# A change to a kernel

A Trainium2 kernel in Tile for eight cores. Each change is traced through the code before it is run; then its result is given, and at the end why.

## The inputs

From the reference program:

~~~python
kernel_name = 'mk_decoder_preln_d1_seqx_r4_fae1e5'
~~~

The reference program's inputs, by name, type and shape, before any split over the cores:

~~~text
x: bfloat16 [2, 1024, 256]
ctx_768: bfloat16 [2, 154, 192]
L0_attn_Wq: bfloat16 [256, 256]
L0_attn_bq: bfloat16 [256]
L0_attn_Wk: bfloat16 [256, 256]
L0_attn_bk: bfloat16 [256]
L0_attn_Wv: bfloat16 [256, 256]
L0_attn_bv: bfloat16 [256]
L0_attn_Wo: bfloat16 [256, 256]
L0_attn_bo: bfloat16 [256]
L0_xattn_w_q: bfloat16 [256, 1024]
L0_xattn_w_k: bfloat16 [192, 1024]
L0_xattn_w_v: bfloat16 [192, 1024]
L0_xattn_w_o: bfloat16 [1024, 256]
L0_xattn_b_o: bfloat16 [256]
L0_ffn_w_router: bfloat16 [16, 256]
L0_ffn_gate_up_proj: bfloat16 [16, 256, 1024]
L0_ffn_down_proj: bfloat16 [16, 512, 256]
L0_ffn_w_gate: bfloat16 [512, 256]
L0_ffn_w_up: bfloat16 [512, 256]
L0_ffn_w_down: bfloat16 [256, 512]
~~~

## The kernel

This version passes the check below.

~~~python
import concourse.bass as bass
import concourse.tile as tile
from concourse import mybir
from concourse.libnrt import PhysicalAddress, logical_to_physical_core_id
from concourse.kernels.custom_comms.operand import get_peer_info
ACT = mybir.ActivationFunctionType
ALU = mybir.AluOpType
AX = mybir.AxisListType
F32, F16, BF = mybir.dt.float32, mybir.dt.float16, mybir.dt.bfloat16
C = 64
def input_shard_spec():
    return {"x": ("core_a", None, None), "ctx_768": ("core_a", None, None)}
def kernel(tc, ins, outs):
    nc = tc.nc
    from contextlib import ExitStack
    with ExitStack() as es:
        body(nc, tc, ins, outs[0], es)
def body(nc, tc, ins, out, es):
    V, S, G, T, SP = nc.vector, nc.scalar, nc.gpsimd, nc.tensor, nc.sync
    cst = es.enter_context(tc.sbuf_pool(name="cst", bufs=1))
    wk = es.enter_context(tc.sbuf_pool(name="wk", bufs=2))
    ps = es.enter_context(tc.psum_pool(name="ps", bufs=2))
    front_cm = tc.sbuf_pool(name="front", bufs=1)
    front = front_cm.__enter__()
    NE_ = 9
    n_ = [0]
    def sb(shape, dt, name):
        return cst.tile(shape, dt, name=name)
    def fr(shape, dt, name):
        return front.tile(shape, dt, name=name)
    def tmp(shape, dt, tag, bufs=2):
        n_[0] += 1
        return wk.tile(shape, dt, name=f"{tag}_{n_[0]}", tag=tag, bufs=bufs)
    def ftmp(shape, dt, tag, bufs=2):
        n_[0] += 1
        return front.tile(shape, dt, name=f"{tag}_{n_[0]}", tag=tag, bufs=bufs)
    def psS(shape=(128, 1024), dt=F32):
        n_[0] += 1
        return ps.tile(list(shape), dt, name=f"S{n_[0]}", tag="S", bufs=2)
    def psM(shape=(128, 512), dt=F32):
        n_[0] += 1
        return ps.tile(list(shape), dt, name=f"M{n_[0]}", tag="M", bufs=2)
    def psA(shape=(128, 512), dt=F32):
        n_[0] += 1
        return ps.tile(list(shape), dt, name=f"A{n_[0]}", tag="A", bufs=2)
    x = ins["x"][0]
    x_all = fr([128, 8, 256], BF, "x_all")
    xq = fr([128, 2, 256], BF, "xq")
    xqv = x.rearrange("(t p j) d -> j p t d", p=128, j=4)
    def load_x(i, n):
        SP.dma_start(out=x_all[:, i:i + n, :], in_=x[128 * i:128 * (i + n)].rearrange("(t p) d -> p t d", p=128))
    jv = S.partition_id() % 4
    load_x(0, 1)
    S.dma_start(out=xq[:, 0, :], in_=xqv[bass.ds(jv, 1), :, 0, :].rearrange("a p d -> (a p) d"))
    load_x(1, 2)
    load_x(3, 1)
    S.dma_start(out=xq[:, 1, :], in_=xqv[bass.ds(jv, 1), :, 1, :].rearrange("a p d -> (a p) d"))
    def loadw(name, rows, cols, nm, eng=None, al=None):
        k = rows // 128
        w = (al or sb)([128, k, cols], BF, nm)
        (eng or SP).dma_start(out=w[:], in_=ins[name].rearrange("(k p) n -> p k n", p=128))
        return w
    Wk_ = loadw("L0_attn_Wk", 256, 256, "Wk_", S, al=fr)
    Wq_ = loadw("L0_attn_Wq", 256, 256, "Wq_", S, al=fr)
    bq = fr([128, 2], BF, "bq")
    SP.dma_start(out=bq[:], in_=ins["L0_attn_bq"].rearrange("(t p) -> p t", p=128), allow_slow_non_contiguous=True)
    bv = fr([128, 2], BF, "bv")
    SP.dma_start(out=bv[:], in_=ins["L0_attn_bv"].rearrange("(t p) -> p t", p=128), allow_slow_non_contiguous=True)
    ctx = ins["ctx_768"][0]
    cx0 = fr([128, 192], BF, "cx0")
    cx1 = fr([128, 192], BF, "cx1")
    SP.dma_start(out=cx0[:], in_=ctx[0:128, :])
    SP.dma_start(out=cx1[0:26, :], in_=ctx[128:154, :])
    wk2 = fr([128, 2, 1024], BF, "wk2")
    wv2 = fr([128, 2, 1024], BF, "wv2")
    def load_w2(w, nm):
        SP.dma_start(out=w[:, 0, :], in_=ins[nm][0:128, :])
        SP.dma_start(out=w[0:64, 1, :], in_=ins[nm][128:192, :])
    load_w2(wk2, "L0_xattn_w_k")
    load_x(4, 2)
    load_x(6, 2)
    Wv_ = loadw("L0_attn_Wv", 256, 256, "Wv_", S, al=fr)
    load_w2(wv2, "L0_xattn_w_v")
    def ones_select(shape, dt, name, sels):
        t = sb(shape, dt, name)
        G.memset(t[:], 1.0)
        for pat, base, cm, op in sels:
            G.affine_select(out=t[:], in_=t[:], pattern=pat, compare_op=op, fill=0.0, base=base, channel_multiplier=cm)
        return t
    idh = ones_select([128, 128], F16, "idh", [([[1, 128]], 0, -1, ALU.is_equal)])
    mhalf = sb([128, 2], F32, "mhalf")
    G.memset(mhalf[:], -0.5)
    dum = sb([128, 1], F32, "dum")
    S.activation(dum[:], mhalf[:, 0:1], ACT.Exp)
    idb = ones_select([128, 128], BF, "idb", [([[1, 128]], 0, -1, ALU.is_equal)])
    hm = ones_select([128, 8, 32], F16, "hm", [([[-16, 8], [0, 32]], 0, 1, ALU.is_ge),
                                               ([[16, 8], [0, 32]], 15, -1, ALU.is_ge)])
    wide = sb([128, 33, 4], BF, "wide")
    G.memset(wide[:], 1.0)
    G.affine_select(out=wide[:], in_=wide[:], pattern=[[4, 33], [1, 4]], compare_op=ALU.is_ge, fill=0.0,
                    base=0, channel_multiplier=-1)
    for w in (wk2, wv2):
        G.memset(w[64:128, 1, :], 0.0)
    def ln_stats(xt, mv, dep=None):
        st = tmp([128, 6], F32, "st")
        i = V.bn_stats(out=st[:], in_=xt)
        if dep is not None:
            after(i, dep)
        V.bn_aggr(out=mv, in_=st[:])
    def rstd_of(var, n, tag):
        r = tmp([128, n], F32, tag + "r", 4)
        v = tmp([128, n], F32, tag + "v", 4)
        V.tensor_scalar(out=v[:], in0=var, scalar1=1e-5, scalar2=None, op0=ALU.add)
        G.tensor_tensor(out=r[:], in0=v[:], in1=mhalf[:, 0:n], op=ALU.pow)
        return r
    KZ = sb([128, 8, 2, 128], F16, "KZ")
    KRf = sb([128, 1280], F16, "KRf")
    KR = KRf[:, 0:1024].rearrange("p (g a n) -> p g a n", g=4, a=2)
    V2 = sb([128, 16, 65], F16, "V2")
    VR = sb([128, 4, 4, 65], F16, "VR")
    def prep_ctx():
        cT = fr([128, 2, 154], BF, "cT")
        G.memset(cT[64:128, 1, :], 0.0)
        pt = psM([128, 2, 256], BF)
        T.transpose(pt[:, 0, 0:128], cx0[:, 0:128], idb[:])
        T.transpose(pt[0:64, 1, 0:128], cx0[:, 128:192], idb[:])
        T.transpose(pt[:, 0, 128:154], cx1[0:26, 0:128], idb[0:26, 0:26])
        T.transpose(pt[0:64, 1, 128:154], cx1[0:26, 128:192], idb[0:26, 0:26])
        V.tensor_copy(cT[:, 0, :], pt[:, 0, 0:154])
        V.tensor_copy(cT[0:64, 1, :], pt[0:64, 1, 0:154])
        cT4 = fr([128, 2, 4, 32], BF, "cT4")
        G.memset(cT4[:], 0.0)
        for i in range(4):
            G.tensor_copy(cT4[:, :, i, 0:26], cT[:, :, 128:154])
        yield
        G.memset(KZ[:], 0.0)
        G.memset(KRf[:], 0.0)
        for g in range(4):
            pk = psM([128, 2, 256])
            for mm in range(2):
                m = 2 * g + mm
                for k in range(2):
                    mi = T.matmul(pk[:, mm, 0:154], lhsT=wk2[:, k, 128 * m:128 * m + 128], rhs=cT[:, k, :], start=k == 0, stop=k == 1)
                    after(mi, tr1)
            ks = ftmp([128, 2, 154], F16, "ks")
            V.tensor_copy(ks[:], pk[:, :, 0:154])
            for e in range(2):
                rows = slice(64 * e, 64 * e + 64)
                G.tensor_copy(KZ[rows, 2 * g:2 * g + 2, e, :], ks[rows, :, 0:128])
                b = 256 * g + 32 * e
                G.tensor_copy(KRf[rows, b:b + 384].rearrange("p (a n) -> p a n", a=2)[:, :, 0:26], ks[rows, :, 128:154])
            yield
        G.memset(VR[:], 0.0)
        G.memset(V2[:, :, 64:65], 1.0)
        for i in range(4):
            G.memset(VR[32 * i:32 * i + 26, :, i, 64:65], 1.0)
        for c in range(2):
            cs = slice(512 * c, 512 * c + 512)
            pv1 = psM([128, 512])
            for k in range(2):
                T.matmul(pv1[:], lhsT=cT[:, k, 0:128], rhs=wv2[:, k, cs], start=k == 0, stop=k == 1)
            V.tensor_copy(V2[:, 8 * c:8 * c + 8, 0:64], pv1[:].rearrange("p (h d) -> p h d", d=64))
            yield
            pv2 = psM([128, 512])
            for k in range(2):
                T.matmul(pv2[:], lhsT=cT4[:, k].rearrange("p a b -> p (a b)"), rhs=wv2[:, k, cs], start=k == 0, stop=k == 1)
            for i in range(4):
                rows = slice(32 * i, 32 * i + 32)
                V.tensor_copy(VR[rows, 2 * c:2 * c + 2, i, 0:64],
                              pv2[rows, :].rearrange("p (g i d) -> p g i d", g=2, i=4)[:, :, i, :])
            yield
    xnT = fr([128, 2, 1024], F16, "xnT")
    xqT = fr([128, 2, 256], F16, "xqT")
    KT = fr([128, 2, 1024], F16, "KT")
    QB = fr([128, 2, 8, 256], F16, "QB")
    Va = fr([128, 8, 16, 17], F16, "Va")
    bqf = sb([128, 2], F32, "bqf")
    def after(inst, dep):
        tc.add_manual_dep(inst.ins, dep.ins.name, mybir.DependencyInfo(
            mybir.DependencyClass.NoSync, mybir.DependencyReason.DATA), reason="order")
    def xt_of(i):
        return x_all[:, i, :] if i < 8 else xq[:, i - 8, :]
    def front_stats(grp, dep=None):
        m = tmp([128, 2, 2], F32, "mv", 5)
        for a, i in enumerate(grp):
            ln_stats(xt_of(i), m[:, a, :], dep)
        return m, rstd_of(m[:, :, 1], 2, "ln1")
    def front_xT(grp, mr, psf, cp):
        m, r = mr
        for a, i in enumerate(grp):
            xn = ftmp([128, 256], F16, "xn", 4)
            last = V.tensor_scalar(out=xn[:], in0=xt_of(i), scalar1=m[:, a, 0:1], scalar2=r[:, a:a + 1],
                                   op0=ALU.subtract, op1=ALU.mult)
            pt = psf([128, 2, 128], F16)
            for k in range(2):
                lastT = T.transpose(pt[:, k, :], xn[:, 128 * k:128 * k + 128], idh[:])
            cp(xnT[:, :, 128 * i:128 * i + 128] if i < 8 else xqT[:, :, 128 * (i - 8):128 * (i - 7)], pt[:])
        return last, lastT
    def kproj(i, n, psf):
        pk = psf([128, 2, 128 * n])
        for t in range(2):
            for k in range(2):
                T.matmul(pk[:, t, :], lhsT=Wk_[:, k, 128 * t:128 * t + 128], rhs=xnT[:, k, 128 * i:128 * (i + n)],
                         start=k == 0, stop=k == 1)
        V.tensor_copy(KT[:, :, 128 * i:128 * (i + n)], pk[:])
    def qproj(qt, psf):
        pq = psf([128, 2, 128])
        qT = ftmp([128, 2, 128], F16, "qT")
        for t in range(2):
            for k in range(2):
                T.matmul(pq[:, t, :], lhsT=Wq_[:, k, 128 * t:128 * t + 128], rhs=xqT[:, k, 128 * qt:128 * qt + 128],
                         start=k == 0, stop=k == 1)
            S.activation(qT[:, t, :], pq[:, t, :], ACT.Identity, bias=bqf[:, t:t + 1])
        for t in range(2):
            V.tensor_tensor(out=QB[:, t, :, 128 * qt:128 * qt + 128].rearrange("p i (a b) -> p i a b", b=32),
                            in0=qT[:, t, :].rearrange("p (a b) -> p a b", b=32).unsqueeze(1).to_broadcast([128, 8, 4, 32]),
                            in1=hm[:].unsqueeze(2).to_broadcast([128, 8, 4, 32]), op=ALU.mult)
    def vproj(i, psf):
        pv_ = psf([128, 256])
        for k in range(2):
            T.matmul(pv_[:], lhsT=xnT[:, k, 128 * i:128 * i + 128], rhs=Wv_[:, k, :], start=k == 0, stop=k == 1)
        V.tensor_copy(Va[:, i, :, 0:16], pv_[:].rearrange("p (h d) -> p h d", h=16))
    m0 = front_stats((0, 1))
    m1 = front_stats((8, 2))
    V.tensor_copy(bqf[:], bq[:])
    front_xT((0, 1), m0, psM, S.copy)
    ap1, tr1 = front_xT((8, 2), m1, psA, S.copy)
    qproj(0, psA)
    kproj(0, 1, psA)
    m2 = front_stats((3, 9), ap1)
    cmask = sb([128, 32], BF, "cmask")
    S.copy(cmask[:], wide[:, 0:32, bass.ds(jv, 1)].rearrange("p a b -> p (a b)"))
    G.memset(Va[:, :, :, 16:17], 1.0)
    def front_rest():
        kproj(1, 2, psM)
        yield
        vproj(0, psM)
        front_xT((3, 9), m2, psM, V.tensor_copy)
        m3 = front_stats((4, 5), ap1)
        yield
        vproj(1, psM)
        kproj(3, 1, psM)
        yield
        vproj(2, psM)
        m4 = front_stats((6, 7), ap1)
        yield
        vproj(3, psM)
        yield
        qproj(1, psM)
        front_xT((4, 5), m3, psM, V.tensor_copy)
        yield
        kproj(4, 2, psM)
        front_xT((6, 7), m4, psM, V.tensor_copy)
        yield
        kproj(6, 2, psM)
        yield
        for i in range(4, 8):
            vproj(i, psM)
            yield
    brow = sb([128, 2, 256], BF, "brow")
    G.memset(brow[:], 0.0)
    SP.dma_start(out=brow[0:1, 0, :], in_=ins["L0_attn_bo"].rearrange("(a n) -> a n", a=1))
    SP.dma_start(out=brow[0:1, 1, :], in_=ins["L0_xattn_b_o"].rearrange("(a n) -> a n", a=1))
    Wo_ = loadw("L0_attn_Wo", 256, 256, "Wo_")
    wq2 = loadw("L0_xattn_w_q", 256, 1024, "wq2")
    wo2 = loadw("L0_xattn_w_o", 1024, 256, "wo2")
    wrn = fr([16, 256], BF, "wrn")
    SP.dma_start(out=wrn[:], in_=ins["L0_ffn_w_router"][:, :])
    wgn = loadw("L0_ffn_w_gate", 512, 256, "wgn", al=fr)
    wun = loadw("L0_ffn_w_up", 512, 256, "wun", al=fr)
    wdn = loadw("L0_ffn_w_down", 256, 512, "wdn", al=fr)
    egu, edn = {}, {}
    def load_expert(e, al):
        egu[e] = al([128, 2, 1024], BF, f"egu{e}")
        edn[e] = al([128, 4, 256], BF, f"edn{e}")
        SP.dma_start(out=egu[e][:], in_=ins["L0_ffn_gate_up_proj"][e].rearrange("(k p) n -> p k n", p=128))
        SP.dma_start(out=edn[e][:], in_=ins["L0_ffn_down_proj"][e].rearrange("(k p) n -> p k n", p=128))
    for e in range(NE_):
        load_expert(e, sb)
    Pz = {}
    for o in (32, 64, 96):
        for r in range(2):
            Pz[o, r] = fr([128, 8, 128], BF, f"Pz{o}_{r}")
            G.memset(Pz[o, r][:, :, 0:o], 0.0)
    E0 = sb([128, 128], BF, "E0")
    G.memset(E0[:], 0.0)
    G.memset(E0[0:1, :], 1.0)
    def late_consts():
        U = ones_select([128, 128], BF, "U", [([[1, 128]], -1, -1, ALU.is_ge)])
        on128 = sb([128, 128], BF, "on128")
        G.memset(on128[:], 1.0)
        iota_s = sb([128, 1024], F16, "iota_s")
        G.iota(iota_s[:], [[1, 1024]], base=0, channel_multiplier=0, allow_small_or_imprecise_dtypes=True)
        pidx = sb([128, 8], F32, "pidx")
        G.iota(pidx[:], [[128, 8]], base=0, channel_multiplier=1, allow_small_or_imprecise_dtypes=True)
        return U, on128, iota_s, pidx
    def prep_res():
        bvb = fr([128, 2, 128], BF, "bvb")
        ib = V.tensor_copy(bvb[:], bv[:].unsqueeze(2).to_broadcast([128, 2, 128]))
        after(ib, ap1)
        pb = psM([128, 256])
        for t in range(2):
            T.matmul(pb[:], lhsT=bvb[:, t, :], rhs=Wo_[:, t, :], start=t == 0, stop=False)
        T.matmul(pb[:], lhsT=E0[:], rhs=brow[:, 0, :], start=False, stop=True)
        xr = sb([128, 2, 256], F32, "xr")
        for t in range(2):
            V.tensor_add(xr[:, t, :], xq[:, t, :], pb[:])
        return xr
    def prep_ffn():
        def tr(dst, srcs):
            pt = psA([128, len(srcs), 128], BF)
            for a, s in enumerate(srcs):
                T.transpose(pt[:, a, :], s, idb[:])
            V.tensor_copy(dst, pt[:])
        wgT = sb([128, 2, 512], BF, "wgT")
        wuT = sb([128, 2, 512], BF, "wuT")
        for wT, wn in ((wgT, wgn), (wuT, wun)):
            for k in range(2):
                tr(wT[:, k, :].rearrange("p (a b) -> p a b", a=4), [wn[:, a, 128 * k:128 * k + 128] for a in range(4)])
        wdT = sb([128, 4, 256], BF, "wdT")
        for k in range(2):
            tr(wdT[:, :, 128 * k:128 * k + 128], [wdn[:, k, 128 * a:128 * a + 128] for a in range(4)])
        return wgT, wuT, wdT
    def prep_router():
        wrT = sb([128, 2, 16], BF, "wrT")
        pt = psA([128, 2, 16], BF)
        for k in range(2):
            T.transpose(pt[:, k, :], wrn[:, 128 * k:128 * k + 128], idb[0:16, 0:16])
        S.copy(wrT[:], pt[:])
        return wrT
    pvps = [psA([128, 16, 17]) for _ in range(2)]
    x1 = sb([128, 2, 256], F32, "x1")
    nz = {32: 0, 64: 0, 96: 0}
    def scores(qt, kb, t):
        d = kb - 4 * qt
        o = max(0, 32 * d)
        s_ = psS([128, 8, 128])
        for a in range(0, 8, 4):
            T.matmul(s_[:, a:a + 4, o:], lhsT=KT[:, t, 128 * kb:128 * kb + 128],
                     rhs=QB[:, t, a:a + 4, 128 * qt + o:128 * qt + 128], start=True, stop=True)
        if o:
            P = Pz[o, nz[o] % 2]
            nz[o] += 1
        else:
            P = ftmp([128, 8, 128], BF, "P0", 3)
        S.activation(P[:, :, o:], s_[:, :, o:], ACT.Exp, scale=0.25)
        if d >= 0:
            V.tensor_tensor(out=P[:, :, o:o + 32], in0=P[:, :, o:o + 32],
                            in1=cmask[:].unsqueeze(1).to_broadcast([128, 8, 32]), op=ALU.mult)
        return P
    def pv(qt, kb, t, P):
        for h in range(8):
            T.matmul(pvps[qt][:, 8 * t + h, :], lhsT=P[:, h, :], rhs=Va[:, kb, 8 * t + h, :],
                     start=kb == 0 and t == 0 and h == 0, stop=kb == 4 * qt + 3 and t == 1 and h == 7, skip_group_check=True)
    def attention(units):
        prev = None
        for u in units:
            P = scores(*u)
            yield
            if prev:
                pv(*prev)
            prev = (*u, P)
        pv(*prev)
    def attn_out(qt):
        rl = tmp([128, 16, 1], F32, "rl")
        V.reciprocal(rl[:], pvps[qt][:, :, 16:17])
        y = tmp([128, 16, 16], F16, "y")
        V.tensor_mul(y[:], pvps[qt][:, :, 0:16], rl[:].to_broadcast([128, 16, 16]))
        yf = y[:].rearrange("p h d -> p (h d)")
        yield
        pt = psM([128, 2, 128], F16)
        for k in range(2):
            T.transpose(pt[:, k, :], yf[:, 128 * k:128 * k + 128], idh[:])
        yT = tmp([128, 2, 128], F16, "yT")
        V.tensor_copy(yT[:], pt[:])
        yield
        po = psM([128, 256])
        for k in range(2):
            T.matmul(po[:], lhsT=yT[:, k, :], rhs=Wo_[:, k, :], start=k == 0, stop=k == 1)
        V.tensor_add(x1[:, qt, :], xr[:, qt, :], po[:])
        yield
    x2 = sb([128, 2, 256], F32, "x2")
    def norm_T(src, tag):
        m_ = tmp([128, 2], F32, "mvq")
        ln_stats(src, m_[:])
        r = rstd_of(m_[:, 1:2], 1, "lnq")
        xn = tmp([128, 256], F16, tag)
        V.tensor_scalar(out=xn[:], in0=src, scalar1=m_[:, 0:1], scalar2=r[:], op0=ALU.subtract, op1=ALU.mult)
        yield
        pt = psM([128, 2, 128], F16)
        for k in range(2):
            T.transpose(pt[:, k, :], xn[:, 128 * k:128 * k + 128], idh[:])
        return xn, pt
    def cross(qt, alt):
        _, pt = yield from norm_T(x1[:, qt, :], "xn1")
        xT = tmp([128, 2, 128], F16, "xT")
        V.tensor_copy(xT[:], pt[:])
        yield
        q2 = tmp([128, 8, 128], F16, "q2")
        P2 = tmp([128, 16, 128], BF, "P2")
        PR = tmp([128, 4, 128], BF, "PR")
        for a in range(2):
            pq = psM([128, 4, 128])
            for m in range(4):
                for k in range(2):
                    T.matmul(pq[:, m, :], lhsT=wq2[:, k, 128 * (4 * a + m):128 * (4 * a + m) + 128], rhs=xT[:, k, :],
                             start=k == 0, stop=k == 1)
            for b in range(2):
                (alt if b else V.tensor_copy)(q2[:, 4 * a + 2 * b:4 * a + 2 * b + 2, :], pq[:, 2 * b:2 * b + 2, :])
            yield
        for half in range(2):
            s_ = psS([128, 8, 128])
            for a in range(8):
                h = 8 * half + a
                T.matmul(s_[:, a, :], lhsT=KZ[:, h // 2, h % 2, :], rhs=q2[:, h // 2, :], start=True, stop=True)
                if a % 4 == 3:
                    S.activation(P2[:, h - 3:h + 1, :], s_[:, a - 3:a + 1, :], ACT.Exp, scale=0.125)
            if half == 0:
                sr = psM([128, 4, 128])
                for g in range(4):
                    for mm in range(2):
                        T.matmul(sr[:, g, :], lhsT=KR[:, g, mm, :], rhs=q2[:, 2 * g + mm, :], start=mm == 0, stop=mm == 1)
                S.activation(PR[:], sr[:], ACT.Exp, scale=0.125)
            yield
        y = tmp([128, 16, 64], F16, "y2", 2)
        yf = y[:].rearrange("p h d -> p (h d)")
        yT = tmp([128, 8, 128], F16, "y2T", 2)
        rl = tmp([128, 16, 1], F32, "rl2")
        for g in range(4):
            o_ = psM([128, 4, 65])
            for i in range(4):
                T.matmul(o_[:, i, :], lhsT=P2[:, 4 * g + i, :], rhs=V2[:, 4 * g + i, :], start=i == 0, stop=False,
                         skip_group_check=True)
            T.matmul(o_[:].rearrange("p i d -> p (i d)"), lhsT=PR[:, g, :], rhs=VR[:, g].rearrange("p i d -> p (i d)"),
                     start=False, stop=True, skip_group_check=True)
            hs = slice(4 * g, 4 * g + 4)
            V.reciprocal(rl[:, hs, :], o_[:, :, 64:65])
            V.tensor_mul(y[:, hs, :], o_[:, :, 0:64], rl[:, hs, :].to_broadcast([128, 4, 64]))
            yield
            pt = psM([128, 2, 128], F16)
            for m in range(2):
                T.transpose(pt[:, m, :], yf[:, 128 * (2 * g + m):128 * (2 * g + m) + 128], idh[:])
            alt(yT[:, 2 * g:2 * g + 2, :], pt[:])
            yield
        po = psM([128, 256])
        for m in range(8):
            T.matmul(po[:], lhsT=yT[:, m, :], rhs=wo2[:, m, :], start=m == 0, stop=False)
        T.matmul(po[:], lhsT=E0[:], rhs=brow[:, 1, :], start=False, stop=True)
        V.tensor_add(x2[:, qt, :], x1[:, qt, :], po[:])
        if qt:
            S.activation(dum[:], rl[:, 15, :], ACT.Silu)
        yield
    xn2 = [None, None]
    x2T = sb([128, 2, 2, 128], F16, "x2T")
    oh = sb([128, 2, 16], BF, "oh")
    idx = sb([128, 2], F32, "idx")
    sc = sb([128, 2], F32, "sc")
    def route(qt):
        xn, pt = yield from norm_T(x2[:, qt, :], f"xn2{qt}")
        xn2[qt] = xn
        V.tensor_copy(x2T[:, :, qt, :], pt[:])
        lg = psM([128, 16])
        for k in range(2):
            T.matmul(lg[:], lhsT=x2T[:, k, qt, :], rhs=wrT[:, k, :], start=k == 0, stop=k == 1)
        ls = tmp([128, 16], F32, "ls")
        V.tensor_copy(ls[:], lg[:])
        m8 = tmp([128, 8], F32, "m8")
        V.max(out=m8[:], in_=ls[:])
        i8 = tmp([128, 8], mybir.dt.uint32, "i8")
        V.max_index(out=i8[:], in_max=m8[:], in_values=ls[:])
        V.tensor_copy(idx[:, qt:qt + 1], i8[:, 0:1])
        V.tensor_scalar(out=oh[:, qt, :], in0=iota_s[:, 0:16], scalar1=idx[:, qt:qt + 1], scalar2=None, op0=ALU.is_equal)
        th = tmp([128, 1], F32, "th")
        S.activation(th[:], m8[:, 0:1], ACT.Tanh, scale=0.5)
        V.tensor_scalar(out=sc[:, qt:qt + 1], in0=th[:], scalar1=0.5, scalar2=0.5, op0=ALU.mult, op1=ALU.add)
        yield
    def ltm(shape, dt, tag, bufs=2):
        n_[0] += 1
        return late.tile(shape, dt, name=f"{tag}_{n_[0]}", tag=tag, bufs=bufs)
    slot = sb([128, 2], F32, "slot")
    pos = sb([128, 2], F32, "pos")
    def dispatch():
        D = []
        sbc = psM([128, 256])
        for qt in range(2):
            pp = psM([128, 16])
            T.matmul(pp[:], lhsT=U[:], rhs=oh[:, qt, :], start=True, stop=qt == 0)
            if qt:
                T.matmul(pp[:], lhsT=on128[:], rhs=oh[:, 0, :], start=False, stop=True)
            jk = tmp([128, 16], F32, "jk")
            V.scalar_tensor_tensor(out=jk[:], in0=pp[:], scalar=1.0, in1=oh[:, qt, :], op0=ALU.mult, op1=ALU.mult,
                                   accum_out=pos[:, qt:qt + 1])
            V.scalar_tensor_tensor(out=slot[:, qt:qt + 1], in0=idx[:, qt:qt + 1], scalar=float(C), in1=pos[:, qt:qt + 1],
                                   op0=ALU.mult, op1=ALU.add)
            d = ltm([128, 1024], F16, "D")
            V.tensor_scalar(out=d[:], in0=iota_s[:], scalar1=slot[:, qt:qt + 1], scalar2=sc[:, qt:qt + 1],
                            op0=ALU.is_equal, op1=ALU.mult)
            D.append(d)
            sl = tmp([128, 128], F16, "sl")
            V.tensor_scalar(out=sl[:], in0=on128[:], scalar1=slot[:, qt:qt + 1], scalar2=None, op0=ALU.mult)
            T.matmul(sbc[:, 128 * qt:128 * qt + 128], lhsT=sl[:], rhs=idh[:], start=True, stop=True)
        sbs = tmp([128, 256], F16, "sbs")
        V.tensor_copy(sbs[:], sbc[:])
        for k in range(2):
            px = psS()
            for c in range(2):
                for qt in range(2):
                    T.matmul(px[:, 512 * c:512 * c + 512], lhsT=xn2[qt][:, 128 * k:128 * k + 128],
                             rhs=D[qt][:, 512 * c:512 * c + 512], start=qt == 0, stop=qt == 1)
            for c in range(2):
                (V.tensor_copy if c else S.copy)(Xd[:, k, 512 * c:512 * c + 512], px[:, 512 * c:512 * c + 512])
        for j in range(8):
            V.tensor_scalar(out=DT[:, j, :], in0=sbs[:], scalar1=pidx[:, j:j + 1], scalar2=None, op0=ALU.is_equal)
    oacc = []
    def shared():
        for qt in range(2):
            oacc.append(psA([128, 256]))
        pg = psS([128, 4, 256])
        pu = psS([128, 4, 256])
        for p_, w in ((pg, wgT), (pu, wuT)):
            for f in range(4):
                for k in range(2):
                    T.matmul(p_[:, f, :], lhsT=w[:, k, 128 * f:128 * f + 128],
                             rhs=x2T[:, k].rearrange("p a b -> p (a b)"), start=k == 0, stop=k == 1)
        sg = ltm([128, 4, 256], BF, "sg")
        S.activation(sg[:], pg[:], ACT.Silu)
        hT = ltm([128, 4, 256], BF, "hT")
        V.tensor_mul(hT[:], sg[:], pu[:])
        for qt in range(2):
            for f in range(4):
                T.matmul(oacc[qt][:], lhsT=hT[:, f, 128 * qt:128 * qt + 128], rhs=wdT[:, f, :], start=f == 0, stop=False,
                         skip_group_check=True)
    def experts():
        for pr in range(8):
            gu = psS([128, 2, 8, C])
            hs = ltm([128, 2, 4, C], BF, "hs")
            for a in range(2):
                e = 2 * pr + a
                for m in range(8):
                    for k in range(2):
                        T.matmul(gu[:, a, m, :], lhsT=egu[e][:, k, 128 * m:128 * m + 128], rhs=Xd[:, k, C * e:C * e + C],
                                 start=k == 0, stop=k == 1)
            sg = ltm([128, 2, 4, C], BF, "sge")
            S.activation(sg[:], gu[:, :, 0:4, :], ACT.Silu)
            V.tensor_mul(hs[:], sg[:], gu[:, :, 4:8, :])
            py = psM([128, 256])
            for f in range(4):
                for a in range(2):
                    T.matmul(py[64 * a:64 * a + 64, :], lhsT=hs[:, a, f, :], rhs=edn[2 * pr + a][:, f, :],
                             start=f == 0, stop=f == 3)
            ys = ltm([128, 256], F16 if False else BF, "ys")
            S.copy(ys[:], py[:])
            for qt in range(2):
                T.matmul(oacc[qt][:], lhsT=DT[:, pr, 128 * qt:128 * qt + 128], rhs=ys[:], start=False, stop=pr == 7,
                         skip_group_check=True)
    def chain(*gens):
        for g in gens:
            yield from g
    def call(f):
        f()
        yield
    def run(main, fill=()):
        fill = iter(fill)
        for _ in main:
            next(fill, None)
        for _ in fill:
            pass
    def steps(g, n):
        while True:
            for i in range(n):
                if next(g, g) is g:
                    return
            yield
    rest = front_rest()
    run(attention([(0, kb, t) for kb in range(4) for t in range(2)]), steps(rest, 2))
    xr = prep_res()
    U, on128, iota_s, pidx = late_consts()
    wrT = prep_router()
    c0 = chain(attn_out(0), cross(0, V.tensor_copy))
    att = attention([(1, kb, t) for kb in range(8) for t in range(2)])
    pc = prep_ctx()
    for n, _ in enumerate(att):
        next(pc, None)
        if n < 7:
            next(c0, None)
    c1 = chain(attn_out(1), cross(1, S.copy))
    for _ in range(3):
        next(c1)
    run(c1, chain(c0, route(0)))
    wgT, wuT, wdT = prep_ffn()
    front_cm.__exit__(None, None, None)
    late = es.enter_context(tc.sbuf_pool(name="late", bufs=1, reuse_waits="tile"))
    def lt(shape, dt, name):
        return late.tile(shape, dt, name=name)
    for e in range(NE_, 16):
        load_expert(e, lt)
    DT = lt([128, 8, 256], F16, "DT")
    Xd = lt([128, 2, 1024], F16, "Xd")
    run(route(1))
    dispatch()
    shared()
    experts()
    ob = sb([128, 2, 256], BF, "ob")
    for qt in range(2):
        V.tensor_add(ob[:, qt, :], x2[:, qt, :], oacc[qt][:])
    gather(nc, tc, ob, out, lt)
def gather(nc, tc, ob, out, sb):
    SP = nc.sync
    gath = sb([128, 2, 2, 4, 256], BF, "gath")
    ov = out.rearrange("b (t p j) d -> b t p j d", p=128, j=4)
    NE = 4
    with tc.collective(replica_groups=[list(range(8))], shared_outs=[gath[:]], sems=1) as cc:
        recv = cc.sems[0]
        for arm in tc.SwitchCoreId([mybir.EngineType.Pool], n=128):
            r = arm.logical % 8
            dst = PhysicalAddress.from_phys(
                logical_to_physical_core_id(arm.logical - r, arm.node_id_4), node_id=arm.node_id_4)
            peer = get_peer_info(arm.pa, dst)
            mask, n = 0, 0
            for i in range(16):
                if peer.peer_dma_mask >> i & 1 and n < NE:
                    mask |= 1 << i
                    n += 1
            assert n == NE
            for t in range(2):
                cc.remote_dma(gath[:, r // 4, t, r % 4, :], ob[:, t, :], remote_sem=recv, pid=dst.pnc, routing_id=dst.rid,
                              dma_engine_mask=mask)
            if r == 0:
                cc.wait_inc(recv, 16 * NE, acquire=[gath[:]])
    pid = SP.partition_id()
    with tc.If(pid == 0):
        for b in range(2):
            for t in range(2):
                SP.dma_start(out=ov[b, t], in_=gath[:, b, t])
~~~

## The check

Each version is built for the chip and then run in the instruction-level simulator with its race detector on. The run must end, and the outputs must be finite and agree with the reference within bounds. A version can fail by a data race, a semaphore race, a deadlock, NaN or inf, wrong values, a read of memory that it has not written, or a refusal by the build. The simulator fills memory that was never written with NaN and refuses most reads of bytes that still belong to an earlier tile. Tile gives a tile its slot at its first write; tiles of one tag take their slots in the order in which the code first writes them, while other ready work may be reordered; a deadlock over slots is found when the kernel is built.

## Change 1, to the kernel above

~~~diff
--- before.py
+++ after.py
@@ -143,7 +143,7 @@
                     mi = T.matmul(pk[:, mm, 0:154], lhsT=wk2[:, k, 128 * m:128 * m + 128], rhs=cT[:, k, :], start=k == 0, stop=k == 1)
                     after(mi, tr1)
             ks = ftmp([128, 2, 154], F16, "ks")
-            V.tensor_copy(ks[:], pk[:, :, 0:154])
+            S.copy(ks[:], pk[:, :, 0:154])
             for e in range(2):
                 rows = slice(64 * e, 64 * e + 64)
                 G.tensor_copy(KZ[rows, 2 * g:2 * g + 2, e, :], ks[rows, :, 0:128])
@@ -159,7 +159,7 @@
             pv1 = psM([128, 512])
             for k in range(2):
                 T.matmul(pv1[:], lhsT=cT[:, k, 0:128], rhs=wv2[:, k, cs], start=k == 0, stop=k == 1)
-            V.tensor_copy(V2[:, 8 * c:8 * c + 8, 0:64], pv1[:].rearrange("p (h d) -> p h d", d=64))
+            S.copy(V2[:, 8 * c:8 * c + 8, 0:64], pv1[:].rearrange("p (h d) -> p h d", d=64))
             yield
             pv2 = psM([128, 512])
             for k in range(2):
@@ -189,7 +189,7 @@
         m, r = mr
         for a, i in enumerate(grp):
             xn = ftmp([128, 256], F16, "xn", 4)
-            last = V.tensor_scalar(out=xn[:], in0=xt_of(i), scalar1=m[:, a, 0:1], scalar2=r[:, a:a + 1],
+            last = (G if 4 <= i < 8 else V).tensor_scalar(out=xn[:], in0=xt_of(i), scalar1=m[:, a, 0:1], scalar2=r[:, a:a + 1],
                                    op0=ALU.subtract, op1=ALU.mult)
             pt = psf([128, 2, 128], F16)
             for k in range(2):
@@ -212,14 +212,14 @@
                          start=k == 0, stop=k == 1)
             S.activation(qT[:, t, :], pq[:, t, :], ACT.Identity, bias=bqf[:, t:t + 1])
         for t in range(2):
-            V.tensor_tensor(out=QB[:, t, :, 128 * qt:128 * qt + 128].rearrange("p i (a b) -> p i a b", b=32),
+            (G if qt else V).tensor_tensor(out=QB[:, t, :, 128 * qt:128 * qt + 128].rearrange("p i (a b) -> p i a b", b=32),
                             in0=qT[:, t, :].rearrange("p (a b) -> p a b", b=32).unsqueeze(1).to_broadcast([128, 8, 4, 32]),
                             in1=hm[:].unsqueeze(2).to_broadcast([128, 8, 4, 32]), op=ALU.mult)
     def vproj(i, psf):
         pv_ = psf([128, 256])
         for k in range(2):
             T.matmul(pv_[:], lhsT=xnT[:, k, 128 * i:128 * i + 128], rhs=Wv_[:, k, :], start=k == 0, stop=k == 1)
-        V.tensor_copy(Va[:, i, :, 0:16], pv_[:].rearrange("p (h d) -> p h d", h=16))
+        (S.copy if i >= 4 else V.tensor_copy)(Va[:, i, :, 0:16], pv_[:].rearrange("p (h d) -> p h d", h=16))
     m0 = front_stats((0, 1))
     m1 = front_stats((8, 2))
     V.tensor_copy(bqf[:], bq[:])
@@ -266,9 +266,9 @@
     wo2 = loadw("L0_xattn_w_o", 1024, 256, "wo2")
     wrn = fr([16, 256], BF, "wrn")
     SP.dma_start(out=wrn[:], in_=ins["L0_ffn_w_router"][:, :])
-    wgn = loadw("L0_ffn_w_gate", 512, 256, "wgn", al=fr)
-    wun = loadw("L0_ffn_w_up", 512, 256, "wun", al=fr)
-    wdn = loadw("L0_ffn_w_down", 256, 512, "wdn", al=fr)
+    wgn = loadw("L0_ffn_w_gate", 512, 256, "wgn")
+    wun = loadw("L0_ffn_w_up", 512, 256, "wun")
+    wdn = loadw("L0_ffn_w_down", 256, 512, "wdn")
     egu, edn = {}, {}
     def load_expert(e, al):
         egu[e] = al([128, 2, 1024], BF, f"egu{e}")
@@ -310,8 +310,8 @@
         def tr(dst, srcs):
             pt = psA([128, len(srcs), 128], BF)
             for a, s in enumerate(srcs):
-                T.transpose(pt[:, a, :], s, idb[:])
-            V.tensor_copy(dst, pt[:])
+                after(T.transpose(pt[:, a, :], s, idb[:]), lastS[-1])
+            (S.copy if n_[0] % 2 else V.tensor_copy)(dst, pt[:])
         wgT = sb([128, 2, 512], BF, "wgT")
         wuT = sb([128, 2, 512], BF, "wuT")
         for wT, wn in ((wgT, wgn), (wuT, wun)):
@@ -331,13 +331,15 @@
     pvps = [psA([128, 16, 17]) for _ in range(2)]
     x1 = sb([128, 2, 256], F32, "x1")
     nz = {32: 0, 64: 0, 96: 0}
+    lastS = []
     def scores(qt, kb, t):
         d = kb - 4 * qt
         o = max(0, 32 * d)
         s_ = psS([128, 8, 128])
         for a in range(0, 8, 4):
-            T.matmul(s_[:, a:a + 4, o:], lhsT=KT[:, t, 128 * kb:128 * kb + 128],
+            mi = T.matmul(s_[:, a:a + 4, o:], lhsT=KT[:, t, 128 * kb:128 * kb + 128],
                      rhs=QB[:, t, a:a + 4, 128 * qt + o:128 * qt + 128], start=True, stop=True)
+        lastS.append(mi)
         if o:
             P = Pz[o, nz[o] % 2]
             nz[o] += 1
@@ -426,21 +428,26 @@
         yf = y[:].rearrange("p h d -> p (h d)")
         yT = tmp([128, 8, 128], F16, "y2T", 2)
         rl = tmp([128, 16, 1], F32, "rl2")
-        for g in range(4):
-            o_ = psM([128, 4, 65])
-            for i in range(4):
-                T.matmul(o_[:, i, :], lhsT=P2[:, 4 * g + i, :], rhs=V2[:, 4 * g + i, :], start=i == 0, stop=False,
-                         skip_group_check=True)
-            T.matmul(o_[:].rearrange("p i d -> p (i d)"), lhsT=PR[:, g, :], rhs=VR[:, g].rearrange("p i d -> p (i d)"),
-                     start=False, stop=True, skip_group_check=True)
-            hs = slice(4 * g, 4 * g + 4)
-            V.reciprocal(rl[:, hs, :], o_[:, :, 64:65])
-            V.tensor_mul(y[:, hs, :], o_[:, :, 0:64], rl[:, hs, :].to_broadcast([128, 4, 64]))
-            yield
-            pt = psM([128, 2, 128], F16)
-            for m in range(2):
-                T.transpose(pt[:, m, :], yf[:, 128 * (2 * g + m):128 * (2 * g + m) + 128], idh[:])
-            alt(yT[:, 2 * g:2 * g + 2, :], pt[:])
+        for half in range(2):
+            o_ = psS([128, 2, 512])
+            ov = [o_[:, b, 0:260].rearrange("p (i d) -> p i d", d=65) for b in range(2)]
+            for b in range(2):
+                g = 2 * half + b
+                for i in range(4):
+                    T.matmul(ov[b][:, i, :], lhsT=P2[:, 4 * g + i, :], rhs=V2[:, 4 * g + i, :], start=i == 0, stop=False,
+                             skip_group_check=True)
+                T.matmul(o_[:, b, 0:260], lhsT=PR[:, g, :], rhs=VR[:, g].rearrange("p i d -> p (i d)"),
+                         start=False, stop=True, skip_group_check=True)
+                hs = slice(4 * g, 4 * g + 4)
+                V.reciprocal(rl[:, hs, :], ov[b][:, :, 64:65])
+                V.tensor_mul(y[:, hs, :], ov[b][:, :, 0:64], rl[:, hs, :].to_broadcast([128, 4, 64]))
+            yield
+            pt = psM([128, 4, 128], F16)
+            for b in range(2):
+                for m in range(2 * b, 2 * b + 2):
+                    mm = 4 * half + m
+                    T.transpose(pt[:, m, :], yf[:, 128 * mm:128 * mm + 128], idh[:])
+                alt(yT[:, 4 * half + 2 * b:4 * half + 2 * b + 2, :], pt[:, 2 * b:2 * b + 2, :])
             yield
         po = psM([128, 256])
         for m in range(8):
@@ -462,12 +469,10 @@
         lg = psM([128, 16])
         for k in range(2):
             T.matmul(lg[:], lhsT=x2T[:, k, qt, :], rhs=wrT[:, k, :], start=k == 0, stop=k == 1)
-        ls = tmp([128, 16], F32, "ls")
-        V.tensor_copy(ls[:], lg[:])
         m8 = tmp([128, 8], F32, "m8")
-        V.max(out=m8[:], in_=ls[:])
+        V.max(out=m8[:], in_=lg[:])
         i8 = tmp([128, 8], mybir.dt.uint32, "i8")
-        V.max_index(out=i8[:], in_max=m8[:], in_values=ls[:])
+        V.max_index(out=i8[:], in_max=m8[:], in_values=lg[:])
         V.tensor_copy(idx[:, qt:qt + 1], i8[:, 0:1])
         V.tensor_scalar(out=oh[:, qt, :], in0=iota_s[:, 0:16], scalar1=idx[:, qt:qt + 1], scalar2=None, op0=ALU.is_equal)
         th = tmp([128, 1], F32, "th")
@@ -479,53 +484,56 @@
         return late.tile(shape, dt, name=f"{tag}_{n_[0]}", tag=tag, bufs=bufs)
     slot = sb([128, 2], F32, "slot")
     pos = sb([128, 2], F32, "pos")
-    def dispatch():
-        D = []
+    D, px = [], []
+    def dispatch(qt):
+        pp = psM([128, 16])
+        T.matmul(pp[:], lhsT=U[:], rhs=oh[:, qt, :], start=True, stop=qt == 0)
+        if qt:
+            T.matmul(pp[:], lhsT=on128[:], rhs=oh[:, 0, :], start=False, stop=True)
+        jk = tmp([128, 16], F32, "jk")
+        V.scalar_tensor_tensor(out=jk[:], in0=pp[:], scalar=1.0, in1=oh[:, qt, :], op0=ALU.mult, op1=ALU.mult,
+                               accum_out=pos[:, qt:qt + 1])
+        V.scalar_tensor_tensor(out=slot[:, qt:qt + 1], in0=idx[:, qt:qt + 1], scalar=float(C), in1=pos[:, qt:qt + 1],
+                               op0=ALU.mult, op1=ALU.add)
+        d = ltm([128, 1024], F16, "D")
+        V.tensor_scalar(out=d[:], in0=iota_s[:], scalar1=slot[:, qt:qt + 1], scalar2=sc[:, qt:qt + 1],
+                        op0=ALU.is_equal, op1=ALU.mult)
+        D.append(d)
+        yield
+        for c in range(2):
+            if qt == 0:
+                px.append(psS([128, 2, 512]))
+            for k in range(2):
+                T.matmul(px[c][:, k, :], lhsT=xn2[qt][:, 128 * k:128 * k + 128], rhs=d[:, 512 * c:512 * c + 512],
+                         start=qt == 0, stop=qt == 1)
+            if qt:
+                V.tensor_copy(Xd[:, 0, 512 * c:512 * c + 512], px[c][:, 0, :])
+                S.copy(Xd[:, 1, 512 * c:512 * c + 512], px[c][:, 1, :])
+        yield
+    def onehot_T():
         sbc = psM([128, 256])
         for qt in range(2):
-            pp = psM([128, 16])
-            T.matmul(pp[:], lhsT=U[:], rhs=oh[:, qt, :], start=True, stop=qt == 0)
-            if qt:
-                T.matmul(pp[:], lhsT=on128[:], rhs=oh[:, 0, :], start=False, stop=True)
-            jk = tmp([128, 16], F32, "jk")
-            V.scalar_tensor_tensor(out=jk[:], in0=pp[:], scalar=1.0, in1=oh[:, qt, :], op0=ALU.mult, op1=ALU.mult,
-                                   accum_out=pos[:, qt:qt + 1])
-            V.scalar_tensor_tensor(out=slot[:, qt:qt + 1], in0=idx[:, qt:qt + 1], scalar=float(C), in1=pos[:, qt:qt + 1],
-                                   op0=ALU.mult, op1=ALU.add)
-            d = ltm([128, 1024], F16, "D")
-            V.tensor_scalar(out=d[:], in0=iota_s[:], scalar1=slot[:, qt:qt + 1], scalar2=sc[:, qt:qt + 1],
-                            op0=ALU.is_equal, op1=ALU.mult)
-            D.append(d)
             sl = tmp([128, 128], F16, "sl")
             V.tensor_scalar(out=sl[:], in0=on128[:], scalar1=slot[:, qt:qt + 1], scalar2=None, op0=ALU.mult)
             T.matmul(sbc[:, 128 * qt:128 * qt + 128], lhsT=sl[:], rhs=idh[:], start=True, stop=True)
         sbs = tmp([128, 256], F16, "sbs")
         V.tensor_copy(sbs[:], sbc[:])
-        for k in range(2):
-            px = psS()
-            for c in range(2):
-                for qt in range(2):
-                    T.matmul(px[:, 512 * c:512 * c + 512], lhsT=xn2[qt][:, 128 * k:128 * k + 128],
-                             rhs=D[qt][:, 512 * c:512 * c + 512], start=qt == 0, stop=qt == 1)
-            for c in range(2):
-                (V.tensor_copy if c else S.copy)(Xd[:, k, 512 * c:512 * c + 512], px[:, 512 * c:512 * c + 512])
         for j in range(8):
             V.tensor_scalar(out=DT[:, j, :], in0=sbs[:], scalar1=pidx[:, j:j + 1], scalar2=None, op0=ALU.is_equal)
     oacc = []
     def shared():
         for qt in range(2):
             oacc.append(psA([128, 256]))
-        pg = psS([128, 4, 256])
-        pu = psS([128, 4, 256])
-        for p_, w in ((pg, wgT), (pu, wuT)):
-            for f in range(4):
+        hT = ltm([128, 4, 256], BF, "hT")
+        for f in range(4):
+            pgu = psM([128, 2, 256])
+            for a, w in enumerate((wgT, wuT)):
                 for k in range(2):
-                    T.matmul(p_[:, f, :], lhsT=w[:, k, 128 * f:128 * f + 128],
+                    T.matmul(pgu[:, a, :], lhsT=w[:, k, 128 * f:128 * f + 128],
                              rhs=x2T[:, k].rearrange("p a b -> p (a b)"), start=k == 0, stop=k == 1)
-        sg = ltm([128, 4, 256], BF, "sg")
-        S.activation(sg[:], pg[:], ACT.Silu)
-        hT = ltm([128, 4, 256], BF, "hT")
-        V.tensor_mul(hT[:], sg[:], pu[:])
+            sg = ltm([128, 256], BF, "sg")
+            S.activation(sg[:], pgu[:, 0, :], ACT.Silu)
+            V.tensor_mul(hT[:, f, :], sg[:], pgu[:, 1, :])
         for qt in range(2):
             for f in range(4):
                 T.matmul(oacc[qt][:], lhsT=hT[:, f, 128 * qt:128 * qt + 128], rhs=wdT[:, f, :], start=f == 0, stop=False,
@@ -548,7 +556,7 @@
                 for a in range(2):
                     T.matmul(py[64 * a:64 * a + 64, :], lhsT=hs[:, a, f, :], rhs=edn[2 * pr + a][:, f, :],
                              start=f == 0, stop=f == 3)
-            ys = ltm([128, 256], F16 if False else BF, "ys")
+            ys = ltm([128, 256], BF, "ys")
             S.copy(ys[:], py[:])
             for qt in range(2):
                 T.matmul(oacc[qt][:], lhsT=DT[:, pr, 128 * qt:128 * qt + 128], rhs=ys[:], start=False, stop=pr == 7,
@@ -581,13 +589,8 @@
     pc = prep_ctx()
     for n, _ in enumerate(att):
         next(pc, None)
-        if n < 7:
+        if n < 11:
             next(c0, None)
-    c1 = chain(attn_out(1), cross(1, S.copy))
-    for _ in range(3):
-        next(c1)
-    run(c1, chain(c0, route(0)))
-    wgT, wuT, wdT = prep_ffn()
     front_cm.__exit__(None, None, None)
     late = es.enter_context(tc.sbuf_pool(name="late", bufs=1, reuse_waits="tile"))
     def lt(shape, dt, name):
@@ -596,9 +599,18 @@
         load_expert(e, lt)
     DT = lt([128, 8, 256], F16, "DT")
     Xd = lt([128, 2, 1024], F16, "Xd")
+    c1 = chain(attn_out(1), cross(1, S.copy))
+    d0 = dispatch(0)
+    def first(g):
+        next(g)
+        yield
+    run(c1, chain(c0, route(0), first(d0)))
+    next(d0)
+    wgT, wuT, wdT = prep_ffn()
     run(route(1))
-    dispatch()
+    run(dispatch(1))
     shared()
+    onehot_T()
     experts()
     ob = sb([128, 2, 256], BF, "ob")
     for qt in range(2):
~~~

### Trace

1. The hunks in order.
   - `ks` and `V2` evacuations move from Vector to Scalar.
   - `xn` for i = 4..7 and `QB` for qt = 1 move to GpSimd.
   - `Va` for i >= 4 is copied by Scalar.
   - `wgn`, `wun`, `wdn` move from `front` to `cst`.
   - The `prep_ffn` transposes get an edge from `lastS[-1]`, and their copies alternate engines. `scores` records `mi`.
   - `cross` evacuates four head groups through two `psS` tiles and two `psM` transposes.
   - `route` drops `ls` and reads `lg` in PSUM.
   - `dispatch` becomes a generator per qt and holds two `px` tiles of tag S. `onehot_T` is split off.
   - `shared` uses `psM` per f.
   - `ys` keeps its dtype.
   - The driver runs `c0` for 11 steps, closes `front` earlier, opens `late` before `c1`, and interleaves `route(0)` and the first part of `d0`.

2. Are the operands legal on their new engines? The GpSimd `tensor_scalar` reads `x_all`, `m`, `r` and writes `xn`, all in SBUF. The GpSimd `tensor_tensor` reads `qT` and `hm` and writes `QB`, all SBUF, with three free dimensions (8, 4, 32). The Trainium skill's PSUM ban for GpSimd is not touched. The Scalar copies read PSUM and write F16 or BF data to SBUF; narrow writes are a problem only into PSUM. `last` from `front_xT` is used only for group (8, 2), which stays on Vector, so `ap1` is unchanged. `r` comes from a GpSimd pow and `xn` is a GpSimd read of it; Tile tracks that dependency.

3. `V.max(in_=lg[:])` and `V.max_index(in_max=m8[:], in_values=lg[:])`: each has one PSUM tensor, with `m8` in SBUF. The skill page on PSUM allows one PSUM input per Vector instruction. `lg` is fp32 with 16 columns, exactly what `ls` held, so the values are equal.

4. Does `cross(0)` read KZ, KR, V2 or VR before `prep_ctx` writes them, now that it runs further? `pc` is stepped before `c0` at each n.
   - `prep_ctx`: n=0 does the transposes, n=1..4 do g=0..3, n=5 does pv1 with c=0, n=6 pv2 with c=0, n=7 pv1 with c=1, n=8 pv2 with c=1, and n=9 ends it.
   - `c0`: steps 1-3 are `attn_out`, 4 the norm, 5 xT, 6-7 q2, 8-9 the scores, 10 the first `o_`, 11 its transposes.
   - Step 8 falls at n=7, after KZ and KR are complete at n=4. Step 10 falls at n=9, after V2 and VR are complete at n=8. Step 11 is n=10, the last allowed by `if n < 11`. Every read follows its write in the code.

5. The `o_` layout: [128, 2, 512] fp32 is 4096 B, two banks, the size of an S slot. `o_[:, b, 0:260]` stays in bank b. For each b, i=0 starts and clears that bank's bits. Heads i=1..3 overwrite their 65 columns, then the PR matmul adds over all 260. Bank 0's result is not disturbed by the start in bank 1. Columns 260..511 are never read.
   For half 0, mm = 0..3 covers yf columns 0..511, which are heads 0..7 (g = 0, 1). For half 1, mm = 4..7 covers heads 8..15. `yT` slots are 0:2, 2:4, then 4:6, 6:8. `pt` [128,4,128] F16 is 1024 B, one bank. The copy of its first half next to the transposes of the second is a same-bank pair, and Tile's bank tracker orders it.

6. Does `front` close too early? After the close come `c1`, the rest of `c0`, `route`, `dispatch`, `prep_ffn`, `shared`, `onehot_T`, `experts` and `gather`. These use tmp tiles, `Wo_`, `xr`, `wq2`, `wo2`, `wrT`, KZ, V2 and brow, all in cst or wk, and tiles of `late`. `prep_ffn` reads `wgn`, `wun`, `wdn`, now in cst because `al` is None. `wrn` was read in `prep_router`, before the close. The final `pv(*prev)` of the attention runs when the for loop asks for a 17th item. `pc` had 16 steps against nine yields, so its front tiles `cT`, `cT4` and `ks` are finished.
   The expert loads into `late` wait for the front tiles' readers, which are earlier in code and need nothing later on the SP queue. No cycle forms.

7. The space sum, in bytes per partition with 32 B padding.
   - cst before: small constants, KZ, KRf, V2, VR and masks 12288; brow, Wo_, wq2, wo2 10240; nine experts 55296; E0, U, on128 768; iota and pidx 2080; xr 2048; three transposed weights 6144; wrT 64; x1 and x2 4096; x2T 1024; oh and small ones 192; ob 1024. Total 95264, and 101408 with the 6144 moved.
   - wk is about 31584.
   - front after the move is about 63936, so the first phase is 196928.
   - late: experts 43008, DT 4096, Xd 4096, D 4096, sg 1024, hT 4096, hs 2048, sge 2048, ys 1024, gath 8192, together 73728. The second phase is 206720.
   - The limit is about 208 KiB, which leaves about 6,100. It fits, though the margin is small.

8. The new hold on tag S: after `first(d0)` stops at the first yield (pp, slot, d), `run(c1, ...)` finishes every S tile of cross(0) and cross(1). `next(d0)` then writes px[0] and px[1], taking both S slots. Before `dispatch(1)` copies them out, does anything ask for S? `prep_ffn` uses `psA`, `route(1)` uses `psM`, and `dispatch(1)` uses `psM` and appends no px when qt = 1. `shared` uses `psM` in any case, and `experts` asks for S only afterwards. No deadlock.

9. The accumulation in px: `px[c][:, k, :]` is one full bank per (c, k). qt=0 starts each bank once and qt=1 adds with start False. All four banks stay held in between, so no other start clears their bits. `Xd[:, k, 512c...]` takes `px[c][:, k, :]`, matching the old contents. Vector and Scalar read different banks. D has two slots and `xn2[0]` keeps its own tag.

10. Are the sources of `dispatch(0)` ready? `oh`, `idx` and `sc` for qt=0 come from `route(0)`, placed before `first(d0)` in the chain; U and `iota_s` are earlier still. `dispatch(1)` follows `route(1)`. `onehot_T` reads both slots after both dispatches and before `experts` reads DT. `late` is bound before any `ltm` call.

11. `shared`: `pgu` is 2048 B, one bank. The a=0 group is finished before a=1's start clears the bits, so its data stays. `hT[:, f, :]` covers f=0..3. The A slots: pvps[0] and pvps[1] are released by both `attn_out` calls, `prep_ffn`'s tiles rotate, then the two `oacc` hold until the end. `sbc` on M is brief.

12. `after(T.transpose(...), lastS[-1])` points to the last scores matmul of the attention, which is earlier in code and on the same queue, so there is no cycle. `lastS` is filled before `prep_ffn` is called. `n_[0] % 2` only chooses an engine. `c1` and `c0` interleave with no M tile held over a yield, and tmp tags have two slots with earlier users already traced.

13. Weighing: no fault was found. The riskiest new access is the two px tiles held across `route(1)`; it is closed by `shared` taking `pgu = psM([128, 2, 256])` and by `if qt == 0:` around `px.append`. What remains open is the small space margin and builder rules for the new GpSimd forms that are not printed. The forecast is a pass.

Verdict before the run: it passes the check (chance of passing: 85 in 100).

### Result

The version passed the check.

## Why change 1 passed

A near version deadlocked:

~~~text
concourse.bass_interp.DeadlockException: Deadlock detected!
Tile S176_1143 (needed by I-1144, InstMatmult from kernel.py::417) is waiting for a slot of tag 'S' of pool 'ps' (bufs=2); all of that tag's slots are held by S174_1137, S175_1140.
If the tiles on a line above must be live at the same time, raise bufs= for their tag or give some of them another tag.
Core 0, ins I-1145, InstMatmult from kernel.py::417 deadlocked waiting for instruction I-1144, InstMatmult from kernel.py::417 to start in instruction I-1145
Core 0, ins I-1146, InstMatmult from kernel.py::417 deadlocked waiting for instruction I-1144, InstMatmult from kernel.py::417 to start in instruction I-1146
[cut]
~~~

From that version to this one:

~~~diff
--- before.py
+++ after.py
@@ -601,5 +601,10 @@
     Xd = lt([128, 2, 1024], F16, "Xd")
     c1 = chain(attn_out(1), cross(1, S.copy))
-    run(c1, chain(c0, route(0), dispatch(0)))
+    d0 = dispatch(0)
+    def first(g):
+        next(g)
+        yield
+    run(c1, chain(c0, route(0), first(d0)))
+    next(d0)
     wgT, wuT, wdT = prep_ffn()
     run(route(1))
~~~

The easiest place to break was tag S with its two slots. `dispatch(0)`, after its first yield, writes `px[0]` and `px[1]`, two `psS` tiles that stay live until `dispatch(1)` copies them into `Xd`. Nothing that runs between and that `dispatch(1)` depends on may ask for S.

In the near version `dispatch(0)` sat in the fill of `run(c1, ...)`. After 11 steps `c0` has three yields left and `route(0)` has two, so the sixth fill step runs dispatch's first part and the seventh writes both `px` tiles. Step 8 of `c1` is the first scores half of `cross(1)`, with `s_ = psS([128, 8, 128])`. That fits the message: S176 waits while S174 and S175 hold both slots. Counting the increments of `n_[0]` through the code gives 173 before the `px` tiles are made, so S174 and S175 are `px[0]` and `px[1]`, and S176 is the `s_` of `cross(1)`. The holders are freed only by `dispatch(1)`, which depends through `route(1)` on `cross(1)`, so the wait closes a cycle.

Here `first(d0)` takes one step and ends, and `next(d0)` stands after `run`, when every S tile of both `cross` calls has been written and has its readers in code. Until `dispatch(1)`, `prep_ffn` takes only A and `route(1)` only M. The rule, slots taken at first write in code order, comes from the stated check and the message. A build-time deadlock gives no program for a chip.

The trace in hindsight. The forecast was right. Step 8 decided it: both S slots are taken only after `run(c1, ...)`, and no one asks for S before they are copied out. Its list agrees with the code. The byte totals of step 7 recount to 196928 and 206720, leaving about 6,100, and the yield counts of step 4 hold.

Step 12 says "tmp tags have two slots with earlier users already traced"; apart from the remark in step 9 on the tag of `xn2[0]`, no earlier step traces the tmp tags, and `rstd_of` and `mv` use 4 and 5 slots. That clause rested on a guess.

Step 13 says that the hold of the two px tiles is closed in part by `shared` taking `psM`. That is not a reason: `shared` comes after `run(dispatch(1))`, which already copies both px tiles out. The hold is safe because `prep_ffn`, `route(1)` and `dispatch(1)` ask for no S tile, as step 8 says.

The pass settles, for the checker, the space margin and the builder's acceptance of the GpSimd forms that step 13 left open.

To carry over. When a generator holding all slots of a PSUM tag across a yield is interleaved with another, count the yields of both and check that no further tile of that tag, on which the code that frees the held ones depends, is first written before that code.
